# A change to a kernel

A Trainium2 kernel in raw Bass. Each change is traced through the code before it is run; then its result is given, and at the end why.

## The inputs

The reference program's inputs, by name, type and shape:

~~~text
x: float32 [16, 128, 1024]
ctx_4096: float32 [16, 128, 1024]
g_xattn: float32 [2]
g_ffn: float32 [2]
L0_xattn_Wq: float32 [128, 128]
L0_xattn_bq: float32 [128]
L0_xattn_Wk: float32 [128, 128]
L0_xattn_bk: float32 [128]
L0_xattn_Wv: float32 [128, 128]
L0_xattn_bv: float32 [128]
L0_xattn_Wo: float32 [128, 128]
L0_xattn_bo: float32 [128]
L0_ffn_gamma: float32 [1024]
L0_ffn_beta: float32 [1024]
L0_ffn_w1: float32 [1024, 1024]
L0_ffn_b1: float32 [1024]
L0_ffn_w3: float32 [1024, 1024]
L0_ffn_b3: float32 [1024]
L1_xattn_Wq: float32 [1024, 1024]
L1_xattn_bq: float32 [1024]
L1_xattn_Wk: float32 [1024, 1024]
L1_xattn_bk: float32 [1024]
L1_xattn_Wv: float32 [1024, 1024]
L1_xattn_bv: float32 [1024]
L1_xattn_interference: float32 [16, 4, 4]
L1_xattn_amp: float32 [1]
L1_xattn_Wo: float32 [1024, 1024]
L1_xattn_bo: float32 [1024]
L1_ffn_gate_w: float32 [2752, 1024]
L1_ffn_up_w: float32 [2752, 1024]
L1_ffn_down_w: float32 [1024, 2752]
L1_ffn_gate_a: float32 [16, 1024]
L1_ffn_gate_b: float32 [2752, 16]
L1_ffn_up_a: float32 [16, 1024]
L1_ffn_up_b: float32 [2752, 16]
L1_ffn_down_a: float32 [16, 2752]
L1_ffn_down_b: float32 [1024, 16]
~~~

## The kernel

This version passes the check below. Parts that the changes do not touch are left out, as marked.

~~~python
from contextlib import ExitStack
import concourse.bass as bass
from concourse import mybir
F32 = mybir.dt.float32
F32R = mybir.dt.float32r
BF16 = mybir.dt.bfloat16
I32 = mybir.dt.int32
ALU = mybir.AluOpType
ACT = mybir.ActivationFunctionType
AX = mybir.AxisListType
P = 128
B = 16
D = 1024
NK = D // P
# ... lines 15 to 19 left out
    def sb(self, name, shape, dt=F32):
        return self.ctx.enter_context(self.nc.sbuf_tensor(f"{self.tag}_{name}", shape, dt))
    def ps(self, name, shape, dt=F32):
        return self.ctx.enter_context(self.nc.psum_tensor(f"{self.tag}_{name}", shape, dt))
    def sem(self, name):
        return self.nc.alloc_semaphore(name=f"{self.tag}_{name}")
# ... lines 26 to 29 left out
def wait_apart(eng, settled, *waits):
    waits = [(sem, value if isinstance(value, int) else eng.to_reg(value)) for sem, value in waits]
    eng.wait_ge(settled, 1)
    for sem, value in waits:
        eng.wait_ge(sem, value)
def window_attention(nc, x_in, ctx_in, gates, wq, wk, wv, wo, bq, bk, bv, bo, x_out):
    H, W = 8, 16
    HD = P // H
    G, NG = 32, P // 32
# ... lines 39 to 43 left out
    XS = 5
# ... lines 45 to 47 left out
        cond = s.sb("cond", [P, 2, D])
# ... lines 49 to 51 left out
        vt = s.sb("vt", [P, NK, P])
# ... lines 53 to 56 left out
        on = s.sb("on", [P, D])
# ... lines 58 to 60 left out
        bias = s.sb("bias", [P, 4])
# ... lines 62 to 64 left out
        ident = s.sb("ident", [P, P])
# ... lines 66 to 75 left out
        mx = s.sb("mx", [P, NK * H])
# ... lines 77 to 85 left out
        S = {n: s.sem(n) for n in names}
        xl = [s.sem(f"xl{i}") for i in range(XS)]
# ... lines 88 to 106 left out
            def store(b):
                sp.wait_ge(S["res"], b + 1)
                sp.dma_start(x_out[b], y[:, :]).then_inc(S["out"], 16)
            def store_values(n):
                sp.wait_ge(S["sbv"], 2 * n + 2)
                if n >= 2:
                    sp.wait_ge(vld[n % 2], 16 * H * (n // 2))
                sp.dma_start(vs[n % 2, PAD:PAD + D, :].rearrange("(k p) c -> p k c", p=P), vt[:, :, :]).then_inc(S["vst"], 16)
# ... lines 115 to 288 left out
                dve.tensor_reduce(mx[:, :], scu, AX.X, ALU.max).then_inc(S["mx"], 1)
            def shift(n):
                dve.wait_ge(S["mx"], n + 1)
                dve.tensor_tensor(scu, scu, mx[:, :].unsqueeze(2).to_broadcast([P, NK * H, W]), ALU.subtract).then_inc(S["sub"], 1)
# ... lines 293 to 303 left out
            def result(b):
                dve.wait_ge(S["wo"], b + 1)
                past(dve, "out", 16 * b)
                dve.scalar_tensor_tensor(out=y[:, :], in0=pvp[:, :], scalar=bias[:, 3:4],
                                         in1=x[:, b % XS, :], op0=ALU.add, op1=ALU.add).then_inc(S["res"], 1)
# ... lines 309 to 420 left out
def layer_norm_steps(nc, dve, S, n, src, st, mv, rstd_ready, tag=""):
# ... lines 422 to 428 left out
def quantized_ffn_queries(nc, x_in, gates, gamma, beta, w1, b1, w3, b3, x_out, wq_in, bq, mixing, amp, q_out):
    QMAX = 127.0
    MAGIC = 1.5 * 2 ** 23
    M = mixing.shape[2]
    NW = 2 * NK
    with ExitStack() as ctx:
# ... lines 435 to 437 left out
        rows = s.sb("rows", [P, 4, D])
        qwh = s.sb("qwh", [P, NK, NK, P], F32R)
        qwl = s.sb("qwl", [P, NK, NK, P], F32R)
        xt = [s.sb(f"xt{i}", [P, 2, NK, 2 * P], F32R) for i in range(2)]
# ... lines 442 to 453 left out
        ident = s.sb("ident", [P, P])
        identb = s.sb("identb", [P, P], BF16)
        ones = s.sb("ones", [P, P])
        diag = s.sb("diag", [P, 2, P])
        gm = s.sb("gm", [P, P // M, M])
        mt = s.sb("mt", [P, NK, M])
        am = s.sb("am", [P, 2])
        braw = s.sb("braw", [P, NK])
        bmix = s.sb("bmix", [P, NK])
# ... lines 463 to 473 left out
        raw = [xn, h, u, r, v]
        NR = len(raw)
        mix = y[:, :].rearrange("p (k g m) -> p k g m", k=NK, m=M)
# ... lines 477 to 481 left out
        gps = s.ps("gps", [P, 2, 512])
# ... lines 483 to 487 left out
        S = {n: s.sem(n) for n in names}
        qo = [s.sem(f"qo{i}") for i in range(2)]
        wld = [s.sem(f"wld{i}") for i in range(NR)]
        qld = [s.sem(f"qld{i}") for i in range(4)]
# ... lines 492 to 508 left out
            def store(b):
                sp.wait_ge(S["res"], b + 1)
                sp.dma_start(x_out[b], y[:, :]).then_inc(S["out"], 16)
            def store_queries(c, m):
                sp.wait_ge(S["ge"], NK * c + 2 * m + 2)
                sp.dma_start(q_out.rearrange("b p n t -> p b n t")[:, 2 * c:2 * c + 2, 2 * m:2 * m + 2, :],
                             yq[m % 2][:, :, :, :]).then_inc(qo[m % 2], 16)
# ... lines 516 to 571 left out
            pool.tensor_copy(identb[:, :], ident[:, :]).then_inc(S["c1"], 1)
# ... lines 573 to 592 left out
            def weights(n):
                i, ob = n // NK, n % NK
                act.wait_ge(S["wt"], n + 1)
                act.copy(wt[:, i, :, P * ob:P * ob + P], tb[:, :, :]).then_inc(S["wte"], 1)
                act.wait_ge(S["dg"], n + 1)
                if i:
                    act.activation(swb[:, 1, P * ob:P * ob + P], sbc[:, n % 2, :], ACT.Copy, scale=g[:, 1:2]).then_inc(S["swb"], 1)
                else:
                    act.copy(swb[:, 0, P * ob:P * ob + P], sbc[:, n % 2, :]).then_inc(S["swb"], 1)
# ... lines 602 to 707 left out
                dve.tensor_tensor(qwl[:, n, :, :], wps[:, :, :], qwh[:, n, :, :], ALU.subtract).then_inc(S["ql"], 1)
            def mixer():
                dve.wait_ge(S["mixl"], 48)
                dve.tensor_scalar(am[:, 1:2], am[:, 0:1], 0.1, None, ALU.mult).then_inc(S["am"], 1)
                dve.wait_ge(S["am"], 1)
                dve.tensor_scalar(mt[:, :, :], mt[:, :, :], am[:, 1:2], None, ALU.mult).then_inc(S["mt"], 1)
# ... lines 714 to 718 left out
                dve.tensor_tensor(mixf, mixf, ident[:, :].unsqueeze(1).to_broadcast([P, NK, P]), ALU.add).then_inc(S["mix"], 1)
# ... lines 720 to 739 left out
                dve.tensor_tensor(x[:, n % 4, :], x[:, n % 4, :], rows[:, 3, :], ALU.add).then_inc(S["xb"], 1)
# ... lines 741 to 769 left out
            def result(n):
                dve.wait_ge(S["mm2"], n + 1)
                dve.wait_ge(S["out"], 16 * n)
                dve.scalar_tensor_tensor(out=y[:, :], in0=ps2[:, :], scalar=sv[:, 0:1], in1=swb[:, 1, :],
                                         op0=ALU.mult, op1=ALU.mult).then_inc(S["t2"], 1)
                dve.wait_ge(S["t2"], n + 1)
                dve.wait_ge(S["xb"], n + 1)
                dve.tensor_tensor(y[:, :], y[:, :], x[:, n % 4, :], ALU.add).then_inc(S["res"], 1)
# ... lines 778 to 852 left out
        def _(pe):
# ... lines 854 to 858 left out
            def weights(n):
                pe.wait_ge(S["wq"], n + 1)
                pe.wait_ge(S["wte"], n)
                turn(xq).then_inc(S["wt"], 1)
                pe.wait_ge(S["dge"], n + 1)
                pe.wait_ge(S["swb"], n)
                pe.matmul(sbc[:, n % 2, :], ones[:, :], diag[:, n % 2, :], start=True, stop=True).then_inc(S["dg"], 1)
# ... lines 866 to 947 left out
                queries(B // 2 - 2, n)
            for a in range(2):
                turn_y(B - 1, a)
# ... lines 951 to 957 stand in the diff
    def flat(rows):
        return rows.rearrange("r n -> (r n)").rearrange("(p c) -> p c", p=P)
    NB = w.shape[0] // P
    M = mixing.shape[2]
    NC = TOK // 512
    with ExitStack() as ctx:
        s = Scope(nc, ctx, tag)
        xh = s.sb("xh", [P, NK, TOK], F32R)
        xl = s.sb("xl", [P, NK, TOK], F32R)
        wraw = early["wraw"]
# ... lines 968 to 974 stand in the diff
        ident = s.sb("ident", [P, P])
        am = s.sb("am", [P, 2])
        braw = s.sb("braw", [P, NB])
# ... lines 978 to 983 stand in the diff
        bps = gps[:, 0, 0:NB]
# ... lines 985 to 994 stand in the diff
            sp.dma_start(am[:, 0:1], everywhere(amp, P)).then_inc(S["consts"], 16)
            sp.dma_start(braw[:, :], bias).then_inc(S["consts"], 16)
            def load_x(n):
                if n >= 2:
                    sp.wait_ge(S["xt"], n - 1)
                sp.dma_start(x[:, n % 2, :], x_in[n]).then_inc(xld[n % 2], 16)
            def load_w(n, i):
                sp.dma_start(wraw[i][:, :], w.rearrange("(o p) n -> o p n", p=P)[n]).then_inc(S["wld"], 16)
            load_x(0)
            load_x(1)
            load_w(0, 0)
            for n in range(2, 8):
                load_x(n)
            sp.wait_ge(S["wld"], 16)
# ... lines 1009 to 1036 stand in the diff
            pool.memset(ident[:, :], 0.0).then_inc(S["c1"], 1)
            pool.wait_ge(S["c1"], 1)
            pool.affine_select(out=ident[:, :], in_=ident[:, :], compare_op=ALU.not_equal, fill=1.0, base=0,
                               pattern=[[-1, P]], channel_multiplier=1)
            pool.affine_select(out=gm[:, :, :], in_=gm[:, :, :], compare_op=ALU.is_ge, fill=0.0, base=0,
                               pattern=[[-M, P // M], [0, M]], channel_multiplier=1).then_inc(S["c1"], 1)
# ... lines 1043 to 1048 stand in the diff
                act.dma_start(factors[:, at:at + width], flat(a)).then_inc(S["factors"], 16)
            def high(c):
                for n in range(4 * c, 4 * c + 4):
                    act.wait_ge(S["xt"], n + 1)
                    act.copy(xh[:, :, P * n:P * n + P], turned(n).rearrange("p (k t) -> p k t", t=P)).then_inc(S["xth"], 1)
            def weights(n, i):
                act.wait_ge(S["wp"], n + 1)
# ... lines 1056 to 1069 stand in the diff
            act.copy(bmix[:, :], bps).then_inc(S["bm"], 1)
            act.wait_ge(S["bm"], 1)
            for c in range(NC):
                if c + 1 < NC:
                    high(c + 1)
                if c == 2:
# ... lines 1076 to 1093 stand in the diff
            dve.wait_ge(S["c1"], 3)
            dve.tensor_scalar(am[:, 1:2], am[:, 0:1], 0.1, None, ALU.mult).then_inc(S["am"], 1)
            dve.wait_ge(S["am"], 1)
            dve.tensor_scalar(mt[:, :, :], mt[:, :, :], am[:, 1:2], None, ALU.mult).then_inc(S["mt"], 1)
            dve.wait_ge(S["mt"], 1)
            for k in range(NK):
                dve.tensor_tensor(mix[:, k, :, :], gm[:, :, :], mt[:, k, :].unsqueeze(1).to_broadcast([P, P // M, M]),
                                  ALU.mult).then_inc(S["mg"], 1)
            dve.wait_ge(S["mg"], NK)
            dve.tensor_tensor(mix[:, :, :, :].rearrange("p k g m -> p k (g m)"), mix[:, :, :, :].rearrange("p k g m -> p k (g m)"),
                              ident[:, :].unsqueeze(1).to_broadcast([P, NK, P]), ALU.add).then_inc(S["mix"], 1)
            def rest(c):
                for n in range(4 * c, 4 * c + 4):
                    dve.wait_ge(S["xth"], n + 1)
                    dve.tensor_tensor(xl[:, :, P * n:P * n + P], turned(n).rearrange("p (k t) -> p k t", t=P),
                                      xh[:, :, P * n:P * n + P], ALU.subtract).then_inc(S["xtl"], 1)
# ... lines 1110 to 1125 stand in the diff
            def turn(n):
                pe.wait_ge(xld[n % 2], 16 * (n // 2) + 16)
                if n >= 2:
                    pe.wait_ge(S["xtl"], n - 1 if n < 13 else n)
                for k in range(NK):
                    m = pe.transpose(turned(n)[:, P * k:P * k + P], x[:, n % 2, P * k:P * k + P], ident[:, :])
                m.then_inc(S["xt"], 1)
            def weights(n, i):
                pe.wait_ge(S["wld"], 16 * n + 16)
                pe.wait_ge(S["wl"], n)
                for k in range(NK):
# ... lines 1137 to 1143 stand in the diff
                    if first:
                        pe.wait_ge(S["xtl"], 4 * c + 4)
                        if c == 0:
# ... lines 1147 to 1152 stand in the diff
                        if first and c < NC - 1 and k % 2 == 0:
                            turn(4 * c + 4 + k // 2)
                        for a, (l, r) in enumerate(((wh, xh), (wh, xl), (wl, xh))):
                            m = pe.matmul(gps[:, c, :], l[i][:, k, :], r[:, k, 512 * c:512 * c + 512],
                                          start=(k == 0 and a == 0), stop=(k == NK - 1 and a == 2))
                    m.then_inc(S["g"], 1)
# ... lines 1159 to 1161 left out
            pe.wait_ge(S["mix"], 1)
            weights(0, 0)
            turn(3)
            for n in range(NB):
# ... lines 1166 to 1188 stand in the diff
    VW = 32
    SCALE = HD ** -0.5
    TURN, ATTEND, BACK = 2, 3, 4
    EVENTS = list("SSSSSSOSWSV")
    RING = len(EVENTS)
    WO_AT = {2: 4, 3: 5, 6: 6, 7: 7}
    with ExitStack() as ctx:
# ... lines 1196 to 1206 stand in the diff
        on = [s.sb(f"on{i}", [P, D]) for i in range(2)]
        oh = s.sb("oh", [P, NK, P], F32R)
        ol = s.sb("ol", [P, NK, P], F32R)
        x, xb, y, yn = early["wo"]
        st = s.sb("st", [P, 2, 6])
        mv = s.sb("mv", [P, 2])
        half = s.sb("half", [P, 1])
        rstd = s.sb("rstd", [P, 1])
# ... lines 1215 to 1221 stand in the diff
        tps = s.ps("tps", [P, U, P])
# ... lines 1223 to 1231 stand in the diff
                c, out = 0, []
                for ev in EVENTS:
                    if not (first and ev in "OW") and not (last and ev == "V"):
# ... lines 1235 to 1237 left out
            before = [("V", 0, 1)] if first else [(ev, c, 1) for ev, c, _ in events(False, False)]
            own = events(first, last)
            every = before + own
            for k, (ev, c, _) in enumerate(own):
                at = k + len(before) - 2
# ... lines 1243 to 1256 left out
        LAST = RING - 1
        def batches(eng, body):
# ... lines 1259 to 1261 left out
            with eng.Fori(1, (B - 2) // 2) as j:
                body(2 * j + 1, 1, False, False)
                body(2 * j + 2, 0, False, False)
            body(B - 1, 1, False, True)
        def lagging(b, c, lag):
# ... lines 1267 to 1283 stand in the diff
            sp.wait_ge(S["wowl"], 5)
            sp.dma_start(x[:, :], x_in[0]).then_inc(S["xl"], 16)
# ... lines 1286 to 1344 stand in the diff
                pool.wait_ge(S["aggr"], 2 * n + 2)
                pool.tensor_tensor(rstd[:, :], mv[:, 1:2], half[:, :], ALU.pow).then_inc(S["rstd"], 1)
            def residual(n):
                pool.wait_ge(S["xl"], 16 * n + 16)
                pool.wait_ge(S["gbo"], 1)
                if isinstance(n, int) and n == 0:
                    pool.wait_ge(S["wowl"], NK)
                pool.wait_ge(S["res"], n)
                pool.tensor_tensor(xb[:, :], x[:, :], gbo[:, :], ALU.add).then_inc(S["xb"], 1)
            batches(pool, body)
# ... lines 1355 to 1358 left out
        def _(act):
# ... lines 1360 to 1377 left out
            def body(b, par, first, last):
                for ev, c, k, holder in schedule(first, last):
# ... lines 1380 to 1393 left out
                    if ev == "O":
                        act.wait_ge(S["ov"], b)
                        act.copy(oh[:, :, :], ring[:, slot_of(par == 0, k), :, :]).then_inc(S["oh"], 1)
            batches(act, body)
# ... lines 1398 to 1401 left out
                evac_pv(n - NK + k - ATTEND, k - ATTEND)
            act.wait_ge(S["ov"], B)
            act.copy(oh[:, :, :], ring[:, LAST % 2, :, :]).then_inc(S["oh"], 1)
# ... lines 1405 to 1411 stand in the diff
                                         in1=woh[:, k, :], op0=ALU.mult, op1=ALU.subtract).then_inc(S["wowl"], 1)
            for k in range(4):
                wo_low(k)
            dve.wait_ge(S["ones"], 4)
            def values(par, sl, n):
                dve.wait_ge(S["vt"], n + 1)
                if not isinstance(n, int) or n >= 2:
                    dve.wait_ge(S["pv"], NK * (n - 1))
# ... lines 1420 to 1437 left out
                dve.tensor_tensor(ol[:, :, :], ring[:, sl, :, :], oh[:, :, :], ALU.subtract).then_inc(S["ol"], 1)
            def result(n, sl):
                dve.wait_ge(S["w"], n + 1)
                dve.wait_ge(S["xb"], n + 1)
                dve.wait_ge(S["out"], 16 * n)
                dve.tensor_tensor(y[:, :], rflat[:, sl, :], xb[:, :], ALU.add).then_inc(S["res"], 1)
# ... lines 1444 to 1447 left out
            def body(b, par, first, last):
                for ev, c, k, holder in schedule(first, last):
                    sl = slot_of(par == 0, k)
# ... lines 1451 to 1453 left out
                        dve.tensor_reduce(mx[:, c % 2, :], ring[:, sl, :, :], AX.X, ALU.max).then_inc(S["mx"], 1)
# ... lines 1455 to 1480 left out
            result(B - 1, (LAST + 1) % 2)
            dve.wait_ge(S["res"], B)
            norm_rows(B - 1)
        @block.tensor
# ... lines 1485 to 1502 stand in the diff
                pe.wait_ge(S["te"], i)
                for u in range(U):
                    m = pe.transpose(tps[:, u, :], e[:, c % 4, u, :], ident[:, :])
                m.then_inc(S["t"], 1)
            def attend(i, par, c, b):
                if c == 0:
                    pe.wait_ge(S["vaf"], b + 1)
                pe.wait_ge(S["te"], i + 1)
                pe.wait_ge(S["pve"], i)
# ... lines 1512 to 1536 left out
            def body(b, par, first, last):
                for ev, c, k, holder in schedule(first, last):
                    sl = slot_of(par == 0, k)
# ... lines 1540 to 1569 left out
def swiglu_ffn(nc, x_in, norm_in, gates, gate_wt, up_wt, down_wt, gate_a, up_a, gate_b, up_b, down_a, down_b, out):
    HID = gate_wt.shape[1]
    NF = -(-HID // P)
    LAST = NF - 1
    REST = HID - LAST * P
    NC = TOK // 512
# ... lines 1576 to 1582 left out
    with ExitStack() as ctx:
        s = Scope(nc, ctx, "g")
        base = -(-nc.sbuf_base // 32) * 32
        ctx.enter_context(nc.sbuf_tensor("g_arena", [P, LAST * SLOT + D], F32R))
        def at(name, slot, shape):
# ... lines 1588 to 1592 left out
        sl = [at(f"sl{i}", 21 + i * 0.1875, [P, 3, P]) for i in range(2)]
# ... lines 1594 to 1597 left out
        raw = [s.sb(f"raw{m}", [P, D]) for m in range(3)]
        act_out = s.sb("act_out", [P, 2, 512])
        xb = [s.sb(f"xb{i}", [P, D]) for i in range(2)]
        h = s.sb("h", [P, RING, 2, 256], F32R)
        ident = s.sb("ident", [P, P])
        g = s.sb("g", [P, 2])
        sg, hf = act_out[:, 0, :], act_out[:, 1, :]
        res = [xb[0][:, :], xb[1][:, :], raw[0][:, :], act_out[:, :, :].rearrange("p a n -> p (a n)")]
        ps = s.ps("ps", [P, 8, 512])
        gps = ps[:, 0:4, :].rearrange("p (b m) n -> p b m n", m=2)
# ... lines 1608 to 1610 left out
        BANK = (4, 6, 0, 2)
# ... lines 1612 to 1615 left out
        S = {n: s.sem(n) for n in names}
        xld = [s.sem(f"xld{i}") for i in range(10)]
        wld = [s.sem(f"wld{m}") for m in range(3)]
# ... lines 1619 to 1628 left out
        def parts(f, m):
# ... lines 1630 to 1811 left out
                pool.tensor_tensor(wt[m][i][:, 1, :], raw[m][:, :], wt[m][i][:, 0, :], ALU.subtract).then_inc(S["wl"], 1)
            low(0, 0, 0)
            low(0, 0, 1)
            def step(f, i):
                if is_last(f):
                    return
                low(f + 1, 1 - i, 0)
                if isinstance(f, int) and f == NF - 4:
                    pool.wait_ge(S["wp"], merged(f + 1, 0) + 1)
                    pool.memset(sl[1][0:UP, 0, REST:P].bitcast(F32), 0.0).then_inc(S["zl"], 1)
                if not is_last(f + 1):
                    low(f + 1, 1 - i, 1)
# ... lines 1824 to 1877 left out
            def step(f, i):
                for c in range(NC):
                    if isinstance(f, int) and f == 0 and c < NC - 1:
                        for n in range(TC * c + TC + 1, min(TC * c + 2 * TC + 1, NT)):
                            high_x(n)
                    gated(f, i, c)
                    if c < 2 and not is_last(f) and not (c and is_last(f + 1)):
                        high(f + 1, 1 - i, c)
                    if is_last(f):
                        for k in range(2 * c, 2 * c + 2):
                            high_down(k)
# ... lines 1889 to 1892 left out
        def _(dve):
# ... lines 1894 to 1913 left out
            def gated(f, i, c):
# ... lines 1915 to 1919 left out
                else:
                    src, rows = gps[:, c % 2, 1, :], slice(0, P)
# ... lines 1922 to 1924 left out
                to = h[rows, 2 * (c % 2):2 * (c % 2) + 2, :, :]
# ... lines 1926 to 1936 left out
            def step(f, i):
                for c in range(NC):
                    if isinstance(f, int) and f == 0 and c < NC - 1:
                        for n in range(TC * c + TC + 1, min(TC * c + 2 * TC + 1, NT)):
                            low_x(n)
                    gated(f, i, c)
                    if c < 3 and not is_last(f) and not (c == 1 and is_last(f + 1)):
                        merge(f + 1, c)
                    if is_last(f):
                        for k in range(2 * c, 2 * c + 2):
                            low_down(k)
# ... lines 1948 to 1950 left out
            def result(q, t):
                n = TC * q + t
                dve.wait_ge(S["pd"], NP * q + NP - 1 + t // 2)
                dve.wait_ge(rld[t], 16 * q + 16)
                dve.tensor_tensor(res[t], ps[:, BANK[t]:BANK[t] + 2, :].rearrange("p a n -> p (a n)"), res[t],
                                  ALU.add).then_inc(S["res"], 1)
# ... lines 1957 to 1960 left out
        def _(pe):
            pe.wait_ge(S["c1"], 2)
            def turn(n):
                src, done, value = place(n)
# ... lines 1965 to 2007 left out
            def step(f, i):
                first = isinstance(f, int) and f == 0
                for c in range(NC):
                    n = NC * f + c
                    if first:
                        pe.wait_ge(S["xtl"], TC * c + TC)
                    if c == 0:
                        pe.wait_ge(S["wl"], parts(f, 0) + 1 if first or is_last(f) else parts(f, 1) + 1)
                    if not (first and c < 2):
                        pe.wait_ge(S["hf"], n - 1)
                    w = product(f, i, c, 0)
                    if first and c == 0:
                        pe.wait_ge(S["wl"], parts(f, 1) + 1)
                    if not is_last(f):
                        w = product(f, i, c, 1)
                    w.then_inc(S["gu"], 1)
                    if c < 3 and not is_last(f) and not (c == 1 and (is_last(f + 1) or together(f + 1))):
                        merge(f + 1, 1 - i, c)
            blocks(pe, step)
            def down_piece(q, p, tile):
# ... lines 2028 to 2031 left out
                for t in (0, 1) if p % 2 == 0 else (2, 3):
# ... lines 2033 to 2041 left out
                    cols = slice(P * (t % 2), P * (t % 2) + P)
                    for o in range(2):
                        os = slice(512 * o, 512 * o + 512)
                        to = ps[:, BANK[t] + o, :]
# ... lines 2046 to 2058 left out
def gated_decoder(nc, a, out):
    def scratch(name, shape):
        return nc.dram_tensor(name, shape, F32, kind="Internal").ap()
    x1, x2, x3 = (scratch(f"x{i}", (B, P, D)) for i in (1, 2, 3))
    x3n = scratch("x3n", (B, P, D))
    x, cond = a["x"], a["ctx_4096"]
    w = {n: a[f"L0_xattn_{n}"] for n in ("Wq", "Wk", "Wv", "Wo", "bq", "bk", "bv", "bo")}
    window_attention(nc, x, cond, a["g_xattn"], w["Wq"], w["Wk"], w["Wv"], w["Wo"],
# ... lines 2067 to 2073 stand in the diff
    rank, hid = a["L1_ffn_down_a"].shape
    names = ("gate_a", "up_a", "down_a", "gate_b", "up_b", "down_b")
    factors = [a["L1_ffn_" + n] for n in names]
# ... lines 2077 to 2085 stand in the diff
def kernel(**inputs):
    import numpy as _np
    import concourse.bacc as _bacc
    from concourse import mybir as _mybir
    from concourse.bass_utils import run_bass_kernel_spmd as _run
    v = {name: _np.asarray(value) for name, value in inputs.items()}
    for name in ["L0_xattn_W" + n for n in "qkvo"] + ["L1_xattn_Wo"] + ["L1_ffn_" + n for n in
# ... lines 2093 to 2100 left out
    mixing = v["L1_xattn_interference"].reshape(heads // per, per, 1, lanes, lanes).transpose(1, 2, 3, 0, 4)
# ... lines 2102 to 2113 left out
~~~

## The check

Each version is built for the chip and then run in the instruction-level simulator with its race detector on. The run must end, and the outputs must be finite and agree with the reference within bounds. A version can fail by a data race, a semaphore race, a deadlock, NaN or inf, wrong values, a read of memory that it has not written, or a refusal by the build. The simulator fills memory that was never written with NaN and refuses most reads of bytes that still belong to an earlier tile.

## Change 1, to the kernel above

~~~diff
--- before.py
+++ after.py
@@ -951,7 +951,8 @@
             for n in range(NK):
                 queries(B // 2 - 1, n)
 TOK = B * P
-def projections(nc, tag, x_in, w, bias, mixing, amp, out, left, right, out_left, out_right, early, E, gates, wot, q_in):
+COPIES = ((0, 0, 1), (0, 1, 0))
+def projections(nc, tag, x_in, w, bias, mixing, amp, q_in, qk, values, left, right, out_left, out_right, early, E, gates, wot):
     jobs = [(a, o, (0, 1, 0)) for a, o in zip(left, out_left)] + [(a, o, (0, 0, 1)) for a, o in zip(right, out_right)]
     widths = [a.shape[0] * a.shape[1] // P for a, _, _ in jobs]
     starts = [sum(widths[:n]) for n in range(len(jobs))]
@@ -968,7 +969,7 @@
         wh = [s.sb(f"wh{i}", [P, NK, P], F32R) for i in range(2)]
         wl = [s.sb(f"wl{i}", [P, NK, P], F32R) for i in range(2)]
         x = early["x"]
-        y = s.sb("y", [P, 2, TOK])
+        y = s.sb("y", [P, 4, TOK // 2])
         mt = s.sb("mt", [P, NK, M])
         mix = s.sb("mix", [P, NK, P // M, M])
         gm = s.sb("gm", [P, P // M, M])
@@ -978,6 +979,7 @@
         bmix = s.sb("bmix", [P, NB])
         factors = early["factors"][:, 0:sum(widths)]
         parts = s.sb("parts", [P, 2, sum(widths)], F32R)
+        qs = parts[:, :, 0:D]
         wps = s.ps("wps", [P, NK, P])
         gps = s.ps("gps", [P, NC, 512])
         tps2 = s.ps("tps", [P, D])
@@ -985,10 +987,24 @@
         def turned(n):
             return tps2[:, :] if n % 2 or n >= 12 else gps[:, 2:4, :].rearrange("p c n -> p (c n)")
         xld = [s.sem(f"xld{i}") for i in range(2)]
-        names = ("consts c1 am mt mg mix xt xth xtl wld wp wh wl bp bm g ge out "
-                 "factors high low stacks").split()
+        names = ("consts c1 am mt mg mix xt xth xtl wld wp wh wl bp bm g ge gl out "
+                 "factors high low stacks qld qh ql qst").split()
         S = {n: s.sem(n) for n in names}
+        kst = [s.sem(f"kst{i}") for i in range(2)]
+        KST = 16 * 2 * len(COPIES[1])
+        QST = 16 * 2 * len(COPIES[0])
         block = ctx.enter_context(nc.Block())
+        def middle_blocks(eng, step):
+            with eng.Fori(0, NK // 2 - 1) as j:
+                for i in range(2):
+                    step(2 * j + 1 + i, 1 - i, True, ((2 * j + i, i),))
+            step(NK - 1, 1, True, ((NK - 2, 0), (NK - 1, 1)))
+            step(NK, 0, False, ((NK, 0), (NK + 1, 1)))
+            with eng.Fori(NK // 2, NB // 2 - 2) as j:
+                for i in range(2):
+                    step(2 * j + 1 + i, 1 - i, False, ((2 * j + 2 + i, i),))
+            step(NB - 3, 1, False, ((NB - 2, 0),))
+            step(NB - 2, 0, False, ((NB - 1, 1),))
         @block.sync
         def _(sp):
             sp.dma_start(mt[:, :, :], mixing).then_inc(S["consts"], 16)
@@ -1009,28 +1025,65 @@
             load_w(1, 1)
             for n in range(8, B):
                 load_x(n)
-            def store(n, i):
-                wait_apart(sp, S["c1"], (S["ge"], NC * n + NC), (S["out"], 16 * n))
-                sp.dma_start(out.rearrange("b p n t -> n p b t")[n],
-                             y[:, i, :].rearrange("p (b t) -> p b t", t=P)).then_inc(S["out"], 16)
-            with sp.Fori(0, NB // 2 - 1) as j:
-                for i in range(2):
-                    wait_apart(sp, S["c1"], (S["wld"], 32 * j + 16 * i + 32), (S["wp"], 2 * j + i + 1))
-                    load_w(2 * j + 2 + i, i)
-                    store(2 * j + i, i)
+            def store_keys(n, h):
+                wait_apart(sp, S["c1"], (S["gl"], NC * n + 2 * h + 2))
+                for j, part in enumerate(COPIES[1]):
+                    for a in range(2):
+                        to = qk[B // 2 * h:B // 2 * h + B // 2].rearrange("b n w a j r t -> n w a j r b t")
+                        sp.dma_start(to[n, 1, a, j], y[64 * a:64 * a + 64, 2 * h + part, :].rearrange("p (b t) -> p b t", t=P)
+                                     ).then_inc(kst[h], 16)
+            def store_values(n, i):
+                if isinstance(n, int):
+                    sp.wait_ge(S["ge"], NC * n + NC)
+                    if n > NK:
+                        sp.wait_ge(S["out"], 16 * (n - NK))
+                else:
+                    wait_apart(sp, S["c1"], (S["ge"], NC * n + NC), (S["out"], 16 * (n - NK)))
+                sp.dma_start(values.rearrange("b p n t -> n p b t")[n - NK],
+                             y[:, 2 * i:2 * i + 2, :].rearrange("p h (b t) -> p (h b) t", t=P)).then_inc(S["out"], 16)
+            def load_queries(b, i):
+                sp.dma_start(x[:, i, :], q_in[b]).then_inc(S["qld"], 16)
+            def store_queries(b, i):
+                wait_apart(sp, S["c1"], (S["ql"], b + 1))
+                for j, part in enumerate(COPIES[0]):
+                    for a in range(2):
+                        to = qk.rearrange("b n w a j r t -> b w a j r n t")
+                        sp.dma_start(to[b, 0, a, j], qs[64 * a:64 * a + 64, part, :].bitcast(F32).rearrange("p (n t) -> p n t", t=P)
+                                     ).then_inc(S["qst"], 16)
+            def step(n, i, key, batches):
+                if not isinstance(n, int) or n + 2 < NB:
+                    wait_apart(sp, S["c1"], (S["wld"], 16 * n + 32), (S["wp"], n + 1))
+                    load_w(n + 2, i)
+                for b, at in batches[0:1]:
+                    load_queries(b, at)
+                if key:
+                    store_keys(n, 0)
+                for b, at in batches[0:1]:
+                    store_queries(b, at)
+                for b, at in batches[1:]:
+                    load_queries(b, at)
+                if key:
+                    store_keys(n, 1)
+                for b, at in batches[1:]:
+                    store_queries(b, at)
+                if not key:
+                    store_values(n, i)
+            step(0, 0, True, ())
             sp.wait_ge(S["xt"], B)
+            middle_blocks(sp, step)
             sp.wait_ge(S["wp"], NB)
-            sp.wait_ge(S["low"], 1)
+            sp.wait_ge(S["ql"], B)
             sp.dma_start(early["g"][:, 0:1], everywhere(gates[1:2], P)).then_inc(E["g"], 16)
-            sp.dma_start(early["q"], q_in[0]).then_inc(E["ql"], 16)
-            sp.wait_ge(S["out"], 16 * NK)
-            sp.dma_start(early["kv"][:, 0:NK, :], out[0][:, 0:NK, :]).then_inc(E["k0"], 16)
+            for h in range(2):
+                sp.wait_ge(kst[h], KST * NK)
+            sp.wait_ge(S["qst"], QST * B)
+            stacked_loads(sp, early["qk"], qk, 0, 0, E["qk0"])
             for k in range(4):
                 sp.dma_start(early["wo"][k][:, :], wot.rearrange("(k p) n -> k p n", p=P)[k]).then_inc(E[f"wo{k}"], 16)
-            store(NB - 2, 0)
-            store(NB - 1, 1)
-            sp.wait_ge(S["out"], 16 * NB)
-            sp.dma_start(early["kv"][:, NK:2 * NK, :], out[0][:, NK:2 * NK, :]).then_inc(E["kvl"], 16)
+            store_values(NB - 1, 1)
+            sp.wait_ge(S["out"], 16 * NK)
+            sp.wait_ge(S["stacks"], 16 * 3 * len(jobs))
+            sp.dma_start(early["v"], values[0]).then_inc(E["vl"], 16)
         @block.gpsimd
         def _(pool):
             pool.memset(gm[:, :, :], 1.0)
@@ -1043,6 +1096,11 @@
             pool.wait_ge(S["c1"], 2)
             pool.affine_select(out=gm[:, :, :], in_=gm[:, :, :], compare_op=ALU.is_ge, fill=0.0, base=M - 1,
                                pattern=[[M, P // M], [0, M]], channel_multiplier=-1).then_inc(S["c1"], 1)
+            def step(n, i, key, batches):
+                for b, at in batches:
+                    pool.wait_ge(S["qh"], b + 1)
+                    pool.tensor_tensor(qs[:, 1, :], x[:, at, :], qs[:, 0, :], ALU.subtract).then_inc(S["ql"], 1)
+            middle_blocks(pool, step)
         @block.scalar
         def _(act):
             for (a, _, _), at, width in zip(jobs, starts, widths):
@@ -1056,14 +1114,33 @@
                 if not isinstance(n, int) or n >= 2:
                     act.wait_ge(S["g"], NC * (n - 1))
                 act.copy(wh[i][:, :, :], wps[:, :, :]).then_inc(S["wh"], 1)
-            def result(n, i, c):
-                slot_free = [(S["out"], 16 * (n - 1))] if c == 0 and not (isinstance(n, int) and n < 2) else []
+            def key_result(n, c):
+                slot_free = [(kst[c // 2], KST * n)] if c % 2 == 0 and not (isinstance(n, int) and n == 0) else []
                 wait_apart(act, S["c1"], (S["g"], NC * n + c + 1), *slot_free)
-                act.activation(y[:, i, bass.ts(c, 512)], gps[:, c, :], ACT.Identity,
+                act.activation(y[:, c // 2 * 2, bass.ts(c % 2, 512)].bitcast(F32R), gps[:, c, :], ACT.Identity,
                                bias=bmix[:, bass.ts(n, 1)]).then_inc(S["ge"], 1)
-            def results(n, i):
+            def value_result(n, i, c):
+                slot_free = []
+                if c == 0:
+                    slot_free = [(kst[i], KST * NK) if isinstance(n, int) and n < NK + 2 else (S["out"], 16 * (n - NK - 1))]
+                wait_apart(act, S["c1"], (S["g"], NC * n + c + 1), *slot_free)
+                act.activation(y[:, 2 * i + c // 2, bass.ts(c % 2, 512)], gps[:, c, :], ACT.Identity,
+                               bias=bmix[:, bass.ts(n, 1)]).then_inc(S["ge"], 1)
+            def query_high(b, at):
+                act.wait_ge(S["qld"], 16 * b + 16)
+                if not (isinstance(b, int) and b == 0):
+                    act.wait_ge(S["qst"], QST * b)
+                act.copy(qs[:, 0, :], x[:, at, :]).then_inc(S["qh"], 1)
+            def step(n, i, key, batches):
+                if not isinstance(n, int) or n + 1 < NB:
+                    weights(n + 1, 1 - i)
                 for c in range(NC):
-                    result(n, i, c)
+                    if key:
+                        key_result(n, c)
+                    else:
+                        value_result(n, i, c)
+                    if c % 2 and c // 2 < len(batches):
+                        query_high(*batches[c // 2])
             high(0)
             weights(0, 0)
             act.wait_ge(S["bp"], 1)
@@ -1076,18 +1153,15 @@
                     weights(1, 1)
                     act.wait_ge(S["factors"], 16 * len(jobs))
                     act.copy(parts[:, 0, :], factors[:, :]).then_inc(S["high"], 1)
-                result(0, 0, c)
+                key_result(0, c)
             act.wait_ge(S["low"], 1)
             for (a, o, which), at, width in zip(jobs, starts, widths):
                 R = a.shape[0]
                 for i, part in enumerate(which):
                     act.dma_start(flat(o[R * i:R * i + R, :]), parts[:, part, at:at + width].bitcast(F32)).then_inc(S["stacks"], 16)
-            with act.Fori(0, NB // 2 - 1) as j:
-                for i in range(2):
-                    weights(2 * j + 2 + i, i)
-                    results(2 * j + 1 + i, 1 - i)
-            results(NB - 1, 1)
             act.wait_ge(S["stacks"], 16 * 3 * len(jobs))
+            middle_blocks(act, step)
+            step(NB - 1, 1, False, ())
         @block.vector
         def _(dve):
             dve.wait_ge(S["consts"], 48)
@@ -1110,16 +1184,27 @@
             def weights(n, i):
                 dve.wait_ge(S["wh"], n + 1)
                 dve.tensor_tensor(wl[i][:, :, :], wps[:, :, :], wh[i][:, :, :], ALU.subtract).then_inc(S["wl"], 1)
+            def key_rest(n, c):
+                wait_apart(dve, S["c1"], (S["ge"], NC * n + c + 1))
+                cols = bass.ts(c % 2, 512)
+                dve.scalar_tensor_tensor(out=y[:, c // 2 * 2 + 1, cols].bitcast(F32R), in0=gps[:, c, :], scalar=bmix[:, bass.ts(n, 1)],
+                                         in1=y[:, c // 2 * 2, cols], op0=ALU.add, op1=ALU.subtract).then_inc(S["gl"], 1)
+            def step(n, i, key, batches):
+                weights(n + 1, 1 - i)
+                for c in range(NC):
+                    if key:
+                        key_rest(n, c)
             rest(0)
             weights(0, 0)
             for c in range(1, NC):
                 rest(c)
-            weights(1, 1)
+                if c == 2:
+                    weights(1, 1)
+                key_rest(0, c - 1)
+            key_rest(0, NC - 1)
             dve.wait_ge(S["high"], 1)
             dve.tensor_tensor(parts[:, 1, :], factors[:, :], parts[:, 0, :], ALU.subtract).then_inc(S["low"], 1)
-            with dve.Fori(1, NB // 2) as j:
-                for i in range(2):
-                    weights(2 * j + i, i)
+            middle_blocks(dve, step)
         @block.tensor
         def _(pe):
             pe.wait_ge(S["c1"], 3)
@@ -1137,7 +1222,7 @@
                     m = pe.matmul(wps[:, k, :], wraw[i][:, P * k:P * k + P],
                                   mix[:, n % NK, :, :].rearrange("p g m -> p (g m)"), start=True, stop=True)
                 m.then_inc(S["wp"], 1)
-            def products(n, i):
+            def products(n, i, key):
                 first = isinstance(n, int) and n == 0
                 pe.wait_ge(S["wl"], n + 1)
                 for c in range(NC):
@@ -1147,6 +1232,8 @@
                             pe.wait_ge(S["bm"], 1)
                         if c == 2:
                             weights(1, 1)
+                    elif key or isinstance(n, int) and n == NK:
+                        pe.wait_ge(S["gl"], NC * n + c - (NC - 1))
                     else:
                         pe.wait_ge(S["ge"], NC * n + c - (NC - 1))
                     for k in range(NK):
@@ -1166,23 +1253,27 @@
                 m = pe.matmul(bps[:, n:n + 1], mix[:, n % NK, :, :].rearrange("p g m -> p (g m)"), braw[:, n:n + 1],
                               start=True, stop=True)
             m.then_inc(S["bp"], 1)
-            products(0, 0)
-            with pe.Fori(0, NB // 2 - 1) as j:
-                for i in range(2):
-                    weights(2 * j + 2 + i, i)
-                    products(2 * j + 1 + i, 1 - i)
-            products(NB - 1, 1)
+            def step(n, i, key, batches):
+                weights(n + 1, 1 - i)
+                products(n, i, key)
+            products(0, 0, True)
+            middle_blocks(pe, step)
+            products(NB - 1, 1, False)
+def stacked_loads(sp, tile, qk, b, r, done):
+    for a in range(2):
+        src = qk.rearrange("b (r n) w a j (d m) t -> b r a (j d) (n w) (m t)", n=2, m=4)
+        sp.dma_start(tile[64 * a:64 * a + 48].rearrange("p n w t -> p (n w) t").bitcast(F32), src[b, r, a]).then_inc(done, 16)
 def lane_tiles(nc, ctx, columns):
     s = Scope(nc, ctx, "early")
     rows = s.sb("x", [P, 2, D])
     raw = [s.sb(f"wraw{i}", [P, D]) for i in range(2)]
     factors = s.sb("factors", [P, max(columns, D)])
-    tiles = {"x": rows, "wraw": raw, "factors": factors, "kv": s.sb("kv", [P, 2 * NK, P]), "g": s.sb("g", [P, 2]),
-             "q": factors[:, 0:D].rearrange("p (k t) -> p k t", t=P),
+    tiles = {"x": rows, "wraw": raw, "factors": factors, "qk": s.sb("qk", [P, 2, 2, 4 * P], F32R), "g": s.sb("g", [P, 2]),
+             "v": factors[:, 0:D].rearrange("p (k t) -> p k t", t=P),
              "wo": [rows[:, 0, :], rows[:, 1, :], raw[0], raw[1]]}
-    sems = {n: s.sem(n) for n in "g ql k0 kvl wo0 wo1 wo2 wo3".split()}
+    sems = {n: s.sem(n) for n in "g qk0 vl wo0 wo1 wo2 wo3".split()}
     return tiles, sems
-def lane_attention(nc, early, E, q_in, kv_in, x_in, wot, bo, x_out, norm_out):
+def lane_attention(nc, early, E, qk_in, v_in, x_in, wot, bo, x_out, norm_out):
     U = 8
     HD = P // U
     M = 4
@@ -1196,11 +1287,9 @@
         s = Scope(nc, ctx, "a")
         woh = s.sb("woh", [P, NK, D], F32R)
         wol = s.sb("wol", [P, NK, D], F32R)
-        q = [early["q"], s.sb("q1", [P, NK, P])]
-        kv = [early["kv"], s.sb("kv1", [P, 2 * NK, P])]
+        qk = [early["qk"]] + [s.sb(f"qk{r}", [P, 2, 2, M * P], F32R) for r in range(1, 4)]
+        v = [early["v"], s.sb("v1", [P, NK, P])]
         va = [s.sb(f"va{i}", [P, NK * U, VW]) for i in range(2)]
-        km = s.sb("km", [P, 2, M, P])
-        um = s.sb("um", [P, M])
         e = s.sb("e", [P, 4, U, P])
         pt = s.sb("pt", [P, 2, U, P])
         ou = [s.sb(f"ou{i}", [P, 2, P]) for i in range(2)]
@@ -1215,7 +1304,6 @@
         gbo = s.sb("gbo", [P, D])
         g = early["g"]
         ident = s.sb("ident", [P, P])
-        um1 = s.sb("um1", [P, 2, 16, M])
         mx = s.sb("mx", [P, 2, U])
         rs = s.sb("rs", [P, 2, U])
         ring = s.ps("ring", [P, 2, U, P])
@@ -1223,9 +1311,10 @@
         vps = s.ps("vps", [P, 512])
         ops = s.ps("ops", [P, 512])
         rflat = ring[:, :, :, :].rearrange("p s u t -> p s (u t)")
-        names = ("consts c1 um gate gbo wow wowl ones km s vt ov w mx sub ex t te pv pve ot rcp on oh ol vaf xl xb res "
+        names = ("consts c1 gate gbo wow wowl ones s vt ov w mx sub ex t te pv pve ot rcp on oh ol vaf xl xb res "
                  "out stats aggr rstd yn ynout").split()
-        S = {n: s.sem(n) for n in names} | {"ql": E["ql"], "kvl": E["kvl"]}
+        S = {n: s.sem(n) for n in names} | {"vl": E["vl"]}
+        qkl = [E["qk0"]] + [s.sem(f"qkl{r}") for r in range(1, 4)]
         block = ctx.enter_context(nc.Block())
         def schedule(first, last):
             def events(first, last):
@@ -1267,17 +1356,20 @@
             return (8 * b + c - lag, b, c - lag) if c >= lag else (8 * b + c - lag, b - 1, c - lag + NK)
         @block.sync
         def _(sp):
-            def load(b, par):
-                sp.dma_start(kv[par][:, :, :], kv_in[b]).then_inc(S["kvl"], 16)
-                sp.dma_start(q[par][:, :, :], q_in[b]).then_inc(S["ql"], 16)
+            def load_values(b, par):
+                sp.dma_start(v[par][:, :, :], v_in[b]).then_inc(S["vl"], 16)
+            def load_stacked(b, r):
+                sp.wait_ge(S["s"], NK * b - NK + 2 * r + 2)
+                stacked_loads(sp, qk[r], qk_in, b, r, qkl[r])
             def load_wo(k):
                 sp.wait_ge(S["wowl"], k - 3)
                 sp.dma_start(early["wo"][k % 4][:, :], wot.rearrange("(k p) n -> k p n", p=P)[k]).then_inc(E[f"wo{k % 4}"], 16)
+            for r in range(1, 4):
+                stacked_loads(sp, qk[r], qk_in, 0, r, qkl[r])
             load_wo(4)
             load_wo(5)
-            sp.wait_ge(S["kvl"], 16)
-            sp.wait_ge(S["ql"], 16)
-            load(1, 1)
+            sp.wait_ge(S["vl"], 16)
+            load_values(1, 1)
             load_wo(6)
             load_wo(7)
             sp.dma_start(gbo[:, :], everywhere(bo, P)).then_inc(S["consts"], 16)
@@ -1286,59 +1378,56 @@
             def store_norm(n):
                 sp.wait_ge(S["yn"], n + 1)
                 sp.dma_start(norm_out[n], yn[:, :]).then_inc(S["ynout"], 16)
+            def load_rows(n):
+                sp.wait_ge(S["xb"], n)
+                sp.dma_start(x[:, :], x_in[n]).then_inc(S["xl"], 16)
+            def store_rows(n):
+                sp.wait_ge(S["res"], n + 1)
+                sp.dma_start(x_out[n], y[:, :]).then_inc(S["out"], 16)
             def batch(b, par):
-                sp.wait_ge(S["kvl"], 16 * b + 32)
-                sp.wait_ge(S["ql"], 16 * b + 32)
-                sp.wait_ge(S["t"], NK * b + NK)
-                load(b + 2, par)
-                sp.wait_ge(S["xb"], b + 1)
-                sp.dma_start(x[:, :], x_in[b + 1]).then_inc(S["xl"], 16)
-                if not isinstance(b, int) or b:
-                    store_norm(b - 1)
-                sp.wait_ge(S["res"], b + 1)
-                sp.dma_start(x_out[b], y[:, :]).then_inc(S["out"], 16)
+                on = not isinstance(b, int)
+                if on or b + 1 < B:
+                    load_stacked(b + 1, 0)
+                if on or b + 2 < B:
+                    sp.wait_ge(S["vl"], 16 * b + 32)
+                    sp.wait_ge(S["vt"], b + 1)
+                    load_values(b + 2, par)
+                if on or b >= 1:
+                    load_rows(b)
+                for r in range(1, 3):
+                    if on or b + 1 < B:
+                        load_stacked(b + 1, r)
+                if on or b >= 2:
+                    store_norm(b - 2)
+                if on or b + 1 < B:
+                    load_stacked(b + 1, 3)
+                if on or b >= 1:
+                    store_rows(b - 1)
             batch(0, 0)
             batch(1, 1)
             with sp.Fori(1, (B - 2) // 2) as j:
                 for par in range(2):
                     batch(2 * j + par, par)
             for b in (B - 2, B - 1):
-                if b == B - 2:
-                    sp.wait_ge(S["xb"], b + 1)
-                    sp.dma_start(x[:, :], x_in[b + 1]).then_inc(S["xl"], 16)
-                store_norm(b - 1)
-                sp.wait_ge(S["res"], b + 1)
-                sp.dma_start(x_out[b], y[:, :]).then_inc(S["out"], 16)
+                batch(b, b % 2)
+            store_norm(B - 2)
+            store_rows(B - 1)
             store_norm(B - 1)
             sp.wait_ge(S["out"], 16 * B)
             sp.wait_ge(S["ynout"], 16 * B)
         @block.gpsimd
         def _(pool):
             pool.memset(half[:, :], -0.5)
-            pool.memset(um1[:, :, :, :], 1.0)
             pool.memset(ident[:, :], 0.0).then_inc(S["c1"], 1)
             pool.wait_ge(S["c1"], 1)
             pool.affine_select(out=ident[:, :], in_=ident[:, :], compare_op=ALU.not_equal, fill=1.0, base=0,
-                               pattern=[[-1, P]], channel_multiplier=1)
-            pool.affine_select(out=um1[:, :, :, :], in_=um1[:, :, :, :], compare_op=ALU.is_equal, fill=0.0, base=0,
-                               pattern=[[-64, 2], [-M, 16], [-1, M]], channel_multiplier=1).then_inc(S["c1"], 1)
+                               pattern=[[-1, P]], channel_multiplier=1).then_inc(S["c1"], 1)
             for i in range(2):
                 pool.memset(va[i][:, :, HD + 1:VW], 0.0).then_inc(S["ones"], 1)
                 pool.memset(va[i][:, :, HD:HD + 1], 1.0).then_inc(S["ones"], 1)
-            pool.wait_ge(S["um"], 1)
             def body(b, par, first, last):
-                if first:
-                    pool.wait_ge(E["k0"], 16)
-                else:
-                    pool.wait_ge(S["kvl"], 16 * b + 16)
-                for c in range(NK):
-                    i = NK * b + c
-                    if not (first and c < 2):
-                        pool.wait_ge(S["s"], i - 1)
-                    pool.tensor_tensor(km[:, c % 2, :, :], um[:, :].unsqueeze(2).to_broadcast([P, M, P]),
-                                       kv[par][:, c, :].unsqueeze(1).to_broadcast([P, M, P]), ALU.mult).then_inc(S["km"], 1)
-                    if c == 1 and not first:
-                        residual(b - 1)
+                if not first:
+                    residual(b - 1)
                 if not isinstance(b, int) or b >= 2:
                     power(b - 2)
             def power(n):
@@ -1405,7 +1494,6 @@
         @block.vector
         def _(dve):
             dve.wait_ge(S["c1"], 2)
-            dve.tensor_reduce(um[:, :], um1[:, :, :, :].rearrange("p a d m -> p m (a d)"), AX.X, ALU.add).then_inc(S["um"], 1)
             def wo_low(k):
                 dve.wait_ge(S["wow"], k + 1)
                 dve.scalar_tensor_tensor(out=wol[:, k, :], in0=early["wo"][k % 4][:, :], scalar=g[:, 1:2],
@@ -1485,18 +1573,19 @@
         def _(pe):
             pe.wait_ge(S["c1"], 2)
             def values(par, sl, b):
-                pe.wait_ge(S["kvl"], 16 * b + 16)
+                pe.wait_ge(S["vl"], 16 * b + 16)
                 for c in range(NK):
-                    m = pe.transpose(ring[:, sl, c, :], kv[par][:, NK + c, :], ident[:, :])
+                    m = pe.transpose(ring[:, sl, c, :], v[par][:, c, :], ident[:, :])
                 m.then_inc(S["vt"], 1)
             def scores(b, par, c, sl):
-                pe.wait_ge(S["km"], NK * b + c + 1)
-                if c == 0:
-                    pe.wait_ge(S["ql"], 16 * b + 16)
-                for a in range(2):
-                    rows = slice(64 * a, 64 * a + 64)
-                    m = pe.matmul(rflat[:, sl, 512 * a:512 * a + 512], q[par][rows, c, :],
-                                  km[rows, c % 2, :, :].rearrange("p m t -> p (m t)"), start=True, stop=True)
+                if c % 2 == 0:
+                    pe.wait_ge(qkl[c // 2], 32 * b + 32)
+                tile = qk[c // 2]
+                for h in range(M):
+                    for a in range(2):
+                        rows = slice(64 * a, 64 * a + 3 * HD)
+                        m = pe.matmul(ring[:, sl, M * a + h, :], tile[rows, c % 2, 0, P * h:P * h + P],
+                                      tile[rows, c % 2, 1, P * h:P * h + P], start=True, stop=True)
                 m.then_inc(S["s"], 1)
             def turn(i, c):
                 pe.wait_ge(S["ex"], i + 1)
@@ -2067,7 +2156,8 @@
                      w["bq"], w["bk"], w["bv"], w["bo"], x1)
     f = {n: a[f"L0_ffn_{n}"] for n in ("gamma", "beta", "w1", "b1", "w3", "b3")}
     q = scratch("q", (B, P, NK, P))
-    kv = scratch("kv", (B, P, 2 * NK, P))
+    qk = scratch("qk", (B, NK, 2, 2, 3, 64, P))
+    v = scratch("v", (B, P, NK, P))
     mixing, amp = a["L1_xattn_interference"], a["L1_xattn_amp"]
     quantized_ffn_queries(nc, x1, a["g_ffn"], f["gamma"], f["beta"], f["w1"], f["b1"], f["w3"], f["b3"], x2,
                           a["L1_xattn_Wq"], a["L1_xattn_bq"], mixing, amp, q)
@@ -2077,9 +2167,9 @@
     stacks = [scratch(n + "_stack", (3 * rank, f.shape[1])) for n, f in zip(names, factors)]
     with ExitStack() as ctx:
         tiles, sems = lane_tiles(nc, ctx, sum(f.shape[0] * f.shape[1] // P for f in factors))
-        projections(nc, "kv", cond, a["L1_xattn_Wkv"], a["L1_xattn_bkv"], mixing, amp, kv,
-                    factors[:3], factors[3:], stacks[:3], stacks[3:], tiles, sems, a["g_xattn"], a["L1_xattn_Wo"], q)
-        lane_attention(nc, tiles, sems, q, kv, x2, a["L1_xattn_Wo"], a["L1_xattn_bo"], x3, x3n)
+        projections(nc, "kv", cond, a["L1_xattn_Wkv"], a["L1_xattn_bkv"], mixing, amp, q, qk, v,
+                    factors[:3], factors[3:], stacks[:3], stacks[3:], tiles, sems, a["g_xattn"], a["L1_xattn_Wo"])
+        lane_attention(nc, tiles, sems, qk, v, x2, a["L1_xattn_Wo"], a["L1_xattn_bo"], x3, x3n)
     gate_a, up_a, down_a, gate_b, up_b, down_b = stacks
     swiglu_ffn(nc, x3, x3n, a["g_ffn"], a["L1_ffn_gate_w"], a["L1_ffn_up_w"], a["L1_ffn_down_w"],
                gate_a, up_a, gate_b, up_b, down_a, down_b, out)
~~~

### Trace

1. Hunks in order.
- `projections` signature: takes `q_in, qk, values`; `COPIES` is added.
- `y` becomes `[P, 4, TOK // 2]`. `qs` is a view of `parts`.
- New semaphores: `gl qld qh ql qst` and `kst[0..1]`. `middle_blocks` is added.
- sync: `store_keys`, `store_values`, `load_queries`, `store_queries`, a new `step` and a new tail.
- gpsimd: a `step` subtracting into `qs[:, 1, :]`.
- scalar: `key_result`, `value_result`, `query_high`, `step`.
- vector: `key_rest`; `weights(1, 1)` moves inside the `rest` loop.
- tensor: `products` waits on `gl` for keys.
- `stacked_loads`, `lane_tiles`: tile `qk` replaces `kv`, `v` replaces `q`.
- `lane_attention`: `km`, `um`, `um1` go; `qk[0..3]`, `v[0..1]`, `qkl` come; sync `batch` is reordered; `scores` uses 48 rows per half.
- Top level: DRAM `qk` and `v` replace `kv`.

2. Shapes. `TOK` is 2048 and `NC` is 4. `y` stays 16 KiB per partition. Chunk c goes to `y[:, c // 2 * 2, ...]`, its low part one row further, so half h holds batches 8h to 8h+7, which is what `qk[B // 2 * h:...]` addresses. `COPIES` gives high, high, low for queries and high, low, high for keys, so the 48 contracted rows make the three products. In `stacked_loads`, j steps 64·128 = 16·512 and d steps 512, so `(j d)` merges into 48 rows. This agrees with `slice(64 * a, 64 * a + 3 * HD)`.

3. Key slot reuse. Each `store_keys(n, h)` issues 3·2 DMAs, 96 on `kst[h]`. `key_result` for c = 0 or 2 waits for `KST * n` = 96n. Since the next store needs a `gl` that follows that wait, increments of two n never mix. Closed.

4. Query path. `middle_blocks` with `NK` = 8, taking `NB` = 16 as keys and values of 1024 columns each suggest: n = 1..6 carry b = 0..5, n = 7 carries 6 and 7, n = 8 carries 8 and 9, n = 9..12 carry 10..13, n = 13 carries 14, n = 14 carries 15. Does `load_queries` overwrite `x` while it is read? Slot b%2 was last used by b−2, and `store_queries(b - 2)` waited for `ql` at b−1, after both readers; the first load follows `sp.wait_ge(S["xt"], B)`. `parts` is free because `act.wait_ge(S["stacks"], ...)` precedes `query_high`. `qs` needs `sum(widths)` of at least 1024, and the shapes in the input list give 1416.

5. Steady-state tensor waits. For n = 8, `gl` is awaited at 32 + c − 3, which is at most 32, the eight key blocks' total. From n = 9 on, `ge` is awaited, and it counts four per block for keys and values alike. Closed.

6. The first block needs running by hand, because `weights(1, 1)` moved on the vector queue. The vector program is now `rest(0)`, `weights(0, 0)`, then
c = 1: `rest(1)`, `key_rest(0, 0)`;
c = 2: `rest(2)`, `weights(1, 1)`, `key_rest(0, 1)`;
c = 3: `rest(3)`, `key_rest(0, 2)`.
`rest(c)` raises `xtl` to 4c+4, so `xtl` stands at 12 when the vector engine reaches `weights(1, 1)`. There it stops on `dve.wait_ge(S["wh"], n + 1)`, that is `wh` ≥ 2.

7. Who raises `wh` to 2? The scalar engine in its `weights(1, 1)`. In its loop over c, the order at c = 2 is `high(c + 1)` = `high(3)` first, and then `if c == 2:` with `weights(1, 1)`. So `wh` reaches 2 only after `high(3)` has finished. `high(3)` waits for `xt` at 13, 14, 15 and 16 in turn.

8. Who raises `xt` to 14? The tensor engine's `turn(13)`. In `products(0, 0, True)` at c = 2 it waits `xtl` ≥ 12 (met by `rest(2)`), runs its own `weights(1, 1)` (needs `wl` ≥ 1, met), then calls `turn(4 * c + 4 + k // 2)`: 12, 13, 14, 15 at k = 0, 2, 4, 6. `turn(12)` waits `xtl` ≥ 11 and passes, giving `xt` = 13. `turn(13)` executes `pe.wait_ge(S["xtl"], n - 1 if n < 13 else n)`, hence `xtl` ≥ 13.

9. Can `xtl` reach 13 otherwise? Its thirteenth increment is `rest(3)` at n = 12, which stands on the vector queue behind `weights(1, 1)`. The only printed increment of `xtl` is in `rest`. The scalar engine can copy n = 12 after `xt` = 13, but then waits for `xt` = 14. The circle is:
- vector waits `wh` ≥ 2, held by scalar;
- scalar, in `high(3)`, waits `xt` ≥ 14, held by tensor;
- tensor, in `turn(13)`, waits `xtl` ≥ 13, held by vector.
The old vector order ran `rest(3)` before `weights(1, 1)`, so the circle was open there. The Trainium skill's PSUM page has the ScalarE and VectorE queues strict FIFO, and its TensorE page lets only weight loads be pulled ahead while matmuls stay in program order, so no engine steps past its wait.

10. Could an earlier point block or race first? At c = 1, `key_rest(0, 0)` waits `ge` ≥ 1, which the scalar engine gives after `high(1)`; that needs turns 4 to 7, the last of which needs `xtl` ≥ 6, from `rest(1)`, already running. At c = 2, `rest(2)` needs `high(2)`, issued by the scalar engine at c = 1, with turns 8 to 11 needing at most `xtl` = 10. Both proceed. Bank use there is guarded: `key_rest(0, 0)` reads `gps` bank 0 after `ge`, and the tensor engine's turns into banks 2 and 3 for even n carry `xtl` waits.

11. Remaining places, briefly. In `lane_attention`, the added 24 KiB of `qk` and 4 KiB of `v1` replace 16 KiB, a growth of 12 KiB; the exact total is not summed here. `load_stacked(b + 1, r)` waits for `s` at 8b + 2r + 2, the two score steps that read tile r. `load_values` waits for `vt`, the only reader of `v`. These are reached only after the projections have ended.

12. Weighing. The circle in step 9 depends on no timing: three in-order engines meet it in the first key block. The space total, not summed here, is merely a possible build refusal. The forecast is a hang in `projections`.

Verdict before the run: it deadlocks (chance of passing: 4 in 100).

### Result

The version deadlocked.

~~~text
DeadlockException: Deadlock detected!
simulate(): machine quiescent with 40 timeline(s) still parked — deadlock:
  core 0 I-10707: parked on SemWait { wait: SyncWait { sync_type: semaphore, id: 115, ant_name: Some("kv_xt"), wait_mode: sem_ge_imm, wait_value: Some(14), wait_reg: None }, receive_overhead_ns: 0 }
  core 0 I-11260: parked on SemWait { wait: SyncWait { sync_type: semaphore, id: 133, ant_name: Some("kv_qh"), wait_mode: sem_ge_reg, wait_value: None, wait_reg: Some("Pool_tmp_11257") }, receive_overhead_ns: 35 }
  core 0 I-11342: parked on SemWait { wait: SyncWait { sync_type: semaphore, id: 115, ant_name: Some("kv_xt"), wait_mode: sem_ge_imm, wait_value: Some(14), wait_reg: None }, receive_overhead_ns: 8 }
  core 0 I-11715: parked on SemWait { wait: SyncWait { sync_type: semaphore, id: 120, ant_name: Some("kv_wh"), wait_mode: sem_ge_imm, wait_value: Some(2), wait_reg: None }, receive_overhead_ns: 7 }
[cut]
~~~

## Trying a fix

Steps 6 to 9 found it: the two waits for kv_xt at 14 and the one for kv_wh at 2 fit that circle. The vector engine's weights(1, 1) must follow rest(3); putting it just before key_rest(0, 2) also matches the scalar order, weights(1, 1) before key_result(0, 2).

~~~diff
--- before.py
+++ after.py
@@ -1199,5 +1199,5 @@
             for c in range(1, NC):
                 rest(c)
-                if c == 2:
+                if c == NC - 1:
                     weights(1, 1)
                 key_rest(0, c - 1)
~~~

With rest(3) first, its n = 12, 13 and 14 raise xtl to 13, 14 and 15, so turns 13 to 15 and high(3) finish and wh reaches 2. The tensor engine needs wl at 2 only in products of block 1. No count or tile changes, and the build already passed. The remaining risk is a fault the hang hid, in the query path, the tile handover or the rewritten scores; the printed waits there look consistent. Chance of passing: 85 in 100.

The patched version passed the check.

The run confirms the move; the patched version was not run on a chip. It cures the circle and gives up only the earlier place of the vector `weights(1, 1)`. "Fit that circle" covers one `kv_xt` wait; the other is `load_x(15)`. "Must" is too strong: scalar `weights(1, 1)` ahead of `high(3)` would also serve. "Only in products of block 1" is false: `weights(2, 0)` waits first, at `pe.wait_ge(S["wl"], n)`.

## Why change 1 failed

An in-order queue cannot reach an increment that stands behind its own wait before that wait is met, and here the wait for `wh` at 2 depends, through the scalar and tensor engines, on the `xtl` increment behind it. That follows from the code's semaphore arithmetic and from the queue order that the Trainium skill's PSUM and TensorE pages state; the weight loads that TensorE may pull ahead raise none of these counts. Before the change, the vector `weights(1, 1)` came after the whole loop, with every `xtl` increment already given. A chip would hang too (not run).

The trace in hindsight. The forecast was right, and steps 6 to 9 decided it. In step 11 the count leaves out `um` and `um1`, 528 bytes per partition that also go, so the growth there is about 11.5 KiB, not 12. The trace left out the sync queue, which also stops in `load_x(15)`; that is a victim, not part of the circle. One doubt was left open: the space total, which the trace did not sum. The failing version was built and simulated, so the build did not refuse it, and the patched version keeps that total unchanged.

To carry over. When a change moves a wait ahead of increments that the same queue gives to other engines, follow the awaited semaphore through every engine's program order, and check that no increment needed on the way stands later on the same queue.
